# A change to a kernel

A Trainium2 kernel in Tile for eight cores. Each change is traced through the code before it is run; then its result is given, and at the end why.

## The inputs

From the reference program:

~~~python
kernel_name = 'mk_vit_tower_d1_tok_img1024_r4_c116bf'
~~~

The reference program's inputs, by name, type and shape, before any split over the cores:

~~~text
x: bfloat16 [64, 3, 64, 64]
L0_tok_W: bfloat16 [256, 768]
L0_tok_b: bfloat16 [256]
L0_tok_pos_emb: bfloat16 [16, 256]
L0_attn_W_q: bfloat16 [256, 256]
L0_attn_W_dkv: bfloat16 [256, 64]
L0_attn_W_uk: bfloat16 [64, 256]
L0_attn_W_uv: bfloat16 [64, 256]
L0_attn_W_o: bfloat16 [256, 256]
L0_attn_ln_gamma: bfloat16 [64]
L0_attn_ln_beta: bfloat16 [64]
L0_ffn_gate_w: bfloat16 [8, 256]
L0_ffn_gate_bias: bfloat16 [8]
L0_ffn_w1: bfloat16 [8, 256, 256]
L0_ffn_w3: bfloat16 [8, 256, 256]
L0_ffn_w2: bfloat16 [8, 256, 256]
L0_ffn_sw1: bfloat16 [512, 256]
L0_ffn_sw3: bfloat16 [512, 256]
L0_ffn_sw2: bfloat16 [256, 512]
~~~

## The kernel

This version passes the check below.

~~~python
from contextlib import ExitStack
import numpy as np
import ml_dtypes
import concourse.tile as tile
from concourse import mybir
from concourse.replica_groups import PhysicalAddress, get_dma_mask_from_physical, logical_to_physical_core_id
BF = mybir.dt.bfloat16
F32 = mybir.dt.float32
AF = mybir.ActivationFunctionType
ALU = mybir.AluOpType
AX = mybir.AxisListType
ALL = ("core_a", "core_b", "hbm")
GROUP = [list(range(8))]
def input_shard_spec():
    return {
        "x": (ALL, None, None, None),
        "L0_ffn_w1": (ALL, None, None),
        "L0_ffn_w3": (ALL, None, None),
        "L0_ffn_w2": (ALL, None, None),
        "L0_ffn_sw1": (ALL, None),
        "L0_ffn_sw3": (ALL, None),
        "L0_ffn_sw2": (ALL, None),
    }
def host_constants():
    p = np.arange(128)
    posel = np.zeros((32, 128))
    posel[:16] = np.arange(16)[:, None] == p[None, :] % 16
    posel[16] = 1.0
    causal = np.zeros((32, 64))
    kk = np.arange(64) % 16
    causal[:16] = np.where(kk[None, :] <= np.arange(16)[:, None], 0.0, -1e30)
    cb = np.concatenate([posel, causal], axis=1).astype(ml_dtypes.bfloat16)
    half = 8
    inv = 1.0 / 10000.0 ** (np.arange(half) / half)
    d = p % 16
    ang = np.arange(16)[None, :] * inv[d % half][:, None]
    cos = np.cos(ang)
    sin = np.sin(ang) * np.where(d < half, -1.0, 1.0)[:, None]
    parity = ((p[:, None] // 16) % 2) == np.arange(2)[None, :]
    cf = np.concatenate([cos, sin, parity], axis=1).astype(np.float32)
    return cb, cf
def kernel(tc: tile.TileContext, ins: dict, outs: list) -> None:
    nc = tc.nc
    out = outs[0]
    cb_h, cf_h = host_constants()
    cb_d = nc.inline_tensor(cb_h, name="const_bf")
    cf_d = nc.inline_tensor(cf_h, name="const_f32")
    V, A, P, mm = nc.vector, nc.scalar, nc.gpsimd, nc.tensor.matmul
    ENG = mybir.EngineType
    with (
        tc.sbuf_pool(name="sb", bufs=1) as sb,
        tc.sbuf_pool(name="wk", bufs=2) as wk,
        tc.psum_pool(name="ph", bufs=1) as ph,
        tc.manual_schedule(engines={ENG.PE, ENG.DVE, ENG.Activation, ENG.Pool}),
    ):
        def T(shape, name, dt=BF):
            return sb.tile(shape, dt, name=name)
        def ps_t(shape):
            return pm.tile(shape, BF, name="tp", tag="mm")
        def ps_m(shape=(128, 512)):
            return pm.tile(list(shape), F32, name="mm", tag="mm")
        stage = ExitStack()
        late = tc.psum_pool(name="pm1", bufs=3)
        pm1 = late.__enter__()
        pm = pm0 = stage.enter_context(tc.psum_pool(name="pm0", bufs=4))
        cb = T([32, 192], "cb")
        ident_t = T([128, 128], "ident")
        identf = T([128, 128], "identf", F32)
        cf = T([128, 34], "cf", F32)
        eps = T([128, 1], "eps", F32)
        wz = T([128, 512], "wz")
        xs = T([96, 16, 4, 16], "xs")
        pb = T([17, 256], "pb")
        wq = T([128, 2, 256], "wq")
        wd = T([128, 2, 64], "wd")
        wukv = T([64, 2, 256], "wukv")
        wo = T([128, 2, 256], "wo")
        gb = T([64, 2], "gb")
        gw = T([8, 256], "gw")
        gbias = T([128, 8], "gbias")
        s13 = T([128, 256], "s13")
        s2 = T([32, 512], "s2")
        dma, dmc = nc.sync.dma_start, nc.gpsimd.dma_start
        V.memset(wz[:], 0.0)
        V.memset(eps[:], 1e-5)
        avg = T([128, 128], "avg")
        V.memset(avg[:], 1.0 / 256)
        VE = T([128, 8, 2, 2, 16], "VE")
        E = T([128, 2, 288], "E")
        V.memset(VE[:], 0.0)
        V.memset(E[:], 0.0)
        OE = T([128, 2, 32], "OE")
        V.memset(OE[:], 0.0)
        for i in range(2):
            V.memset(OE[:, i, i * 16:(i + 1) * 16], 1.0)
        navg = T([128, 128], "navg")
        V.memset(navg[:], -1.0 / 256)
        ya = T([128, 7, 256], "ya")
        V.memset(ya[:], 0.0)
        cen = T([128, 128], "cen")
        wT = T([128, 6, 256], "wT")
        mine = [T([128, 512], "mine%d" % i) for i in range(3)] + [T([128, 128], "mine3")]
        A.preload_act_table_set("natural_log_exp_and_others")
        dmc(out=cb[:], in_=cb_d[:, :])
        P.memset(ident_t[:], 1.0)
        P.affine_select(out=ident_t[:], in_=ident_t[:], pattern=[[-1, 128]], compare_op=ALU.is_equal, fill=0.0, base=0, channel_multiplier=1)
        dmc(out=pb[0:16, :], in_=ins["L0_tok_pos_emb"][:, :])
        dmc(out=pb[16:17, :], in_=ins["L0_tok_b"][:].unsqueeze(0))
        dmc(out=wd[:], in_=ins["L0_attn_W_dkv"].rearrange("(a p) f -> p a f", p=128))
        dma(out=xs[:], in_=ins["x"].rearrange("b c (ph i) (pw j) -> (b c ph) i pw j", i=16, j=16))
        nc.sync.dma_start_transpose(out=wT[:], in_=ins["L0_tok_W"][:, :])
        dma(out=wq[:], in_=ins["L0_attn_W_q"].rearrange("(a p) f -> p a f", p=128))
        wtr = lambda m, n: nc.sync.dma_start_transpose(out=m[:].rearrange("p (k o) -> p k o", k=2), in_=ins["L0_ffn_" + n].rearrange("e o i -> (e o) i"))
        dma(out=gw[:], in_=ins["L0_ffn_gate_w"][:, :])
        wtr(mine[0], "w1")
        dma(out=s13[0:64, :], in_=ins["L0_ffn_sw1"][:, :])
        dma(out=s13[64:128, :], in_=ins["L0_ffn_sw3"][:, :])
        dma(out=s2[:], in_=ins["L0_ffn_sw2"][:, :])
        wtr(mine[1], "w3")
        wtr(mine[2], "w2")
        dma(out=wukv[:, 1, :], in_=ins["L0_attn_W_uv"][:, :])
        dma(out=wo[:], in_=ins["L0_attn_W_o"].rearrange("(a p) f -> p a f", p=128))
        dma(out=gbias[:], in_=ins["L0_ffn_gate_bias"][:].unsqueeze(0).to_broadcast([128, 8]))
        dmc(out=wukv[:, 0, :], in_=ins["L0_attn_W_uk"][:, :])
        wqr = T([128, 2, 256], "wqr")
        wukr = T([64, 256], "wukr")
        q4 = lambda t: t.rearrange("p (h s d) -> p h s d", s=2, d=8)
        dmc(out=gb[:, 0:1], in_=ins["L0_attn_ln_gamma"][:].unsqueeze(1))
        dmc(out=gb[:, 1:2], in_=ins["L0_attn_ln_beta"][:].unsqueeze(1))
        dmc(out=cf[:], in_=cf_d[:, :])
        for s in range(2):
            P.tensor_copy(q4(wukr[:])[:, :, s, :], q4(wukv[:, 0, :])[:, :, 1 - s, :])
        for k in range(2):
            for s in range(2):
                P.tensor_copy(q4(wqr[:, k, :])[:, :, s, :], q4(wq[:, k, :])[:, :, 1 - s, :])
        gbf = T([64, 2], "gbf", F32)
        ident = ident_t[:]
        posel = cb[0:17, 0:128]
        selq = cb[0:16, 0:128]
        causal = cb[0:16, 128:192]
        cs = cf[:, 0:32].rearrange("p (r t) -> p r t", r=2)
        par = cf[:, 32:34]
        def bank():
            return pm1.tile([128, 512], F32, name="mm", tag="mm")
        def warm(n, w=None, cols=128):
            w = bank() if w is None else w
            for _ in range(n):
                mm(w[:, 0:cols], lhsT=wz[:, 0:128], rhs=wz[:, 0:cols], start=True, stop=True)
        w0 = bank()
        warm(20, w0)
        xq = T([96, 4, 16, 16], "xq")
        xT_p = [ps_t([128, 3, 4, 8, 4]) for _ in range(2)]
        for ih in range(2):
            V.tensor_copy(xq[:].rearrange("p w i j -> p i w j")[:, ih * 8:ih * 8 + 8], xs[:, ih * 8:ih * 8 + 8])
            for pw in range(4):
                nc.tensor.transpose(xT_p[ih][:, :, pw].rearrange("p c b h -> p b c h"),
                                    xq[:, pw, ih * 8:(ih + 1) * 8, :].rearrange("p i j -> p (i j)"), ident[0:96, 0:96])
        xT = [T([128, 3, 32, 4], "xT%d" % i) for i in range(2)]
        for e, i in ((V.tensor_copy, 0), (A.copy, 1)):
            e(xT[i][:], xT_p[i][:].rearrange("p c w b h -> p c (b h) w"))
        h = ph.tile([128, 256], F32, name="h")
        def hmm(kt):
            mm(h[:], lhsT=xT[kt % 2][:, kt // 2].rearrange("p a b -> p (a b)"), rhs=wT[:, kt], start=kt == 0, stop=kt == 5, skip_group_check=True)
        f2 = lambda t: t.rearrange("p a b -> p (a b)")
        warm(3, w0)
        V.tensor_tensor(out=cen[:], in0=ident, in1=navg[:], op=ALU.add)
        V.tensor_copy(identf[:], ident)
        for kt in (0, 2, 4):
            hmm(kt)
        mm(h[:], lhsT=posel, rhs=pb[:], start=False, stop=False, skip_group_check=True)
        for kt in (1, 3, 5):
            hmm(kt)
        rw, mn = T([128, 2], "rw"), T([128, 2], "mn")
        with nc.allow_low_precision("row sums for centring"):
            V.tensor_reduce(out=rw[:], in_=wd[:], axis=AX.X, op=ALU.add)
        ad_p = ps_m()
        for o, w in ((slice(0, 64), wd[:]), (slice(64, 65), rw[:].unsqueeze(2))):
            for k in range(2):
                mm(ad_p[:, o], lhsT=navg[:], rhs=w[:, k], start=k == 0, stop=k == 1)
        nad = T([128, 64], "nad")
        V.tensor_copy(nad[:], ad_p[:, 0:64])
        V.tensor_scalar(out=mn[:], in0=rw[:], scalar1=ad_p[:, 64:65], scalar2=-1.0 / 64, op0=ALU.add, op1=ALU.mult)
        def stats(src):
            st = wk.tile([128, 6], F32, name="st", tag="st")
            mv = wk.tile([128, 2], F32, name="mv", tag="mv")
            V.bn_stats(out=st[:], in_=src)
            V.bn_aggr(out=mv[:], in_=st[:])
            return mv
        mine_s = T([128, 4, 64], "mine_s")
        gwT = T([128, 2, 8], "gwT")
        hb = T([128, 256], "hb")
        A.copy(hb[:], h[:])
        st1, stl, mv1, mvl = T([128, 6], "st1", F32), T([128, 6], "stl", F32), T([128, 2], "mv1", F32), T([128, 2], "mvl", F32)
        va, rs1, rsl = T([128, 2], "va", F32), T([128, 1], "rs1", F32), T([128, 1], "rsl", F32)
        l2 = T([128, 2], "l2", F32)
        V.bn_stats(out=st1[:], in_=hb[:])
        warm(6, w0)
        hb_p = ps_t([128, 2, 128])
        for k in range(2):
            nc.tensor.transpose(hb_p[:, k], hb[:, k * 128:(k + 1) * 128], ident)
        hbT = T([128, 2, 128], "hbT")
        V.tensor_copy(hbT[:], hb_p[:])
        V.bn_aggr(out=mv1[:], in_=st1[:])
        V.tensor_scalar(out=va[:, 0:1], in0=mv1[:, 1:2], scalar1=1e-5, scalar2=None, op0=ALU.add)
        V.tensor_scalar(out=va[:, 1:2], in0=va[:, 0:1], scalar1=1e-5, scalar2=None, op0=ALU.mult)
        A.activation(out=l2[:, 0:1], in_=va[:, 0:1], func=AF.Ln)
        A.activation(out=rs1[:], in_=l2[:, 0:1], func=AF.Exp, scale=-0.5)
        warm(4, w0)
        hc_p = ps_m()
        lat = ps_m()
        for k in range(2):
            for j, w in enumerate((wd[:, k, :], nad[:], mn[:, k:k + 1].to_broadcast([128, 64]))):
                mm(lat[:, 0:64], lhsT=hbT[:, k], rhs=w, start=k + j == 0, stop=k + j == 3)
        for k in range(2):
            for j in range(2):
                mm(hc_p[:, k * 128:(k + 1) * 128], lhsT=(cen if j == k else navg)[:], rhs=hbT[:, j], start=j == 0, stop=j == 1)
        hcT = T([128, 2, 128], "hcT")
        A.copy(f2(hcT[:]), hc_p[:, 0:256])
        t_p = pm1.tile([128, 512], BF, name="tp", tag="mm")
        for k in range(2):
            nc.tensor.transpose(t_p[:, k * 128:(k + 1) * 128], s13[:, k * 128:(k + 1) * 128], ident)
        for k in range(2):
            nc.tensor.transpose(t_p[:, 256 + k * 8:264 + k * 8], gw[:, k * 128:(k + 1) * 128], ident[0:8, 0:8])
        for k in range(4):
            nc.tensor.transpose(t_p[:, 272 + k * 32:304 + k * 32], s2[:, k * 128:(k + 1) * 128], ident[0:32, 0:32])
        V.bn_stats(out=stl[:], in_=lat[:, 0:64])
        V.bn_aggr(out=mvl[:], in_=stl[:])
        A.activation(out=l2[:, 1:2], in_=mvl[:, 1:2], func=AF.Ln, bias=va[:, 1:2])
        A.activation(out=rsl[:], in_=l2[:, 1:2], func=AF.Exp, scale=-0.5)
        A.copy(f2(gwT[:]), t_p[:, 256:272])
        latn = T([128, 64], "latn")
        A.activation(out=latn[:], in_=lat[:, 0:64], func=AF.Copy, scale=rsl[:])
        A.copy(f2(mine_s[:]), t_p[:, 0:256])
        A.copy(mine[3][:], t_p[:, 272:400])
        P.tensor_copy(gbf[:], gb[:])
        wkg = T([64, 2, 256], "wkg")
        for r, w in enumerate((wukv[:, 0, :], wukr[:])):
            P.tensor_scalar(out=wkg[:, r], in0=w, scalar1=gbf[:, 0:1], scalar2=None, op0=ALU.mult)
        rs_p = ps_m()
        mm(rs_p[:, 0:128], lhsT=rs1[:].to_broadcast([128, 128]), rhs=identf[:], start=True, stop=True)
        q_p = [ps_m(), ps_m()]
        for r, w in enumerate((wq, wqr)):
            for hg in range(2):
                o = hg * 128
                for k in range(2):
                    mm(q_p[r][:, o:o + 128], lhsT=w[:, k, hg * 128:(hg + 1) * 128], rhs=hcT[:, k], start=k == 0, stop=k == 1)
        ev1, ev3, ev2 = [T([128, 8, 512], "ev%d" % i) for i in range(3)]
        evs2 = T([128, 8, 128], "evs2")
        every_s = T([128, 4, 8, 64], "every_s")
        parts = [(e[:], m[:], "R p f -> S p R f") for e, m in zip((ev1, ev3, evs2, ev2), (mine[0], mine[1], mine[3], mine[2]))]
        parts.insert(0, (every_s[:], mine_s[:], "R p k i -> S p k R i"))
        tq = T([128, 2, 2, 128], "tq")
        v3 = lambda t: t.rearrange("p (a t) -> p a t", t=16)
        v4 = lambda t: t.rearrange("p (r a t) -> p r a t", r=2, t=16)
        bcs = lambda n: cs.unsqueeze(2).to_broadcast([128, 2, n, 16])
        qv = [t[:, 0:256].rearrange("p (g t) -> p g t", g=2) for t in q_p]
        bc1 = lambda r: csq[:, r].rearrange("p b t -> p (b t)").unsqueeze(1).to_broadcast([128, 2, 128])
        csq = T([128, 2, 8, 16], "csq", F32)
        V.tensor_tensor(out=csq[:], in0=rs_p[:, 0:128].rearrange("p (b t) -> p b t", t=16).unsqueeze(1).to_broadcast([128, 2, 8, 16]),
                        in1=cs.unsqueeze(2).to_broadcast([128, 2, 8, 16]), op=ALU.mult)
        warm(4, w0)
        w1 = pm.tile([128, 512], F32, name="mm", tag="mm")
        pm = pm1
        l_p = ps_t([64, 128])
        nc.tensor.transpose(l_p[:], latn[:], ident)
        latT, latV = T([64, 128], "latT"), T([64, 128], "latV")
        qT = T([128, 256], "qT")
        A.copy(latT[:], l_p[:])
        A.activation(out=latV[:], in_=l_p[:], func=AF.Identity, scale=gbf[:, 0:1], bias=gbf[:, 1:2])
        for r in range(2):
            V.tensor_tensor(out=tq[:, r], in0=qv[r], in1=bc1(r), op=ALU.mult)
        V.tensor_tensor(out=qT[:], in0=tq[:, 0].rearrange("p g t -> p (g t)"), in1=tq[:, 1].rearrange("p g t -> p (g t)"), op=ALU.add)
        k_p = [ps_m(), ps_m()]
        for j in range(2):
            for hg in range(2):
                for r, w in enumerate((wukv[:, 0, :], wukr[:])):
                    rows = slice(hg * 128, hg * 128 + 128)
                    lw, rw_ = (wkg[:, r, rows], latT[:]) if j else (w[:, rows], gb[:, 1:2].to_broadcast([64, 128]))
                    mm(k_p[hg][:, r * 128:r * 128 + 128], lhsT=lw, rhs=rw_, start=j + r == 0, stop=j == 1, skip_group_check=True)
        warm(7, w1)
        v_p = ps_m()
        mm(v_p[:, 0:256], lhsT=latV[:], rhs=wukv[:, 1, :], start=True, stop=True)
        QE = T([128, 16, 2, 16], "QE")
        for i in range(2):
            A.activation(out=QE[:, :, i, :], in_=v3(qT[:]), func=AF.Copy, scale=par[:, i:i + 1])
        for i in range(2):
            A.copy(VE[:, :, i, i, :], v_p[:, 0:256].rearrange("p (g i t) -> p g i t", i=2, t=16)[:, :, i, :])
        tk = T([128, 2, 2, 128], "tk")
        kT = T([128, 2, 8, 16], "kT")
        kv = [t[:, 0:256].rearrange("p (r a t) -> p r a t", r=2, t=16) for t in k_p]
        for hg in range(2):
            V.tensor_tensor(out=tk[:, :, hg].rearrange("p r (a t) -> p r a t", t=16), in0=kv[hg], in1=bcs(8), op=ALU.mult)
        for hg in range(2):
            V.tensor_tensor(out=kT[:, hg].rearrange("p b t -> p (b t)"), in0=tk[:, 0, hg], in1=tk[:, 1, hg], op=ALU.add)
        stage.close()
        pq = stage.enter_context(tc.psum_pool(name="pq1", bufs=1))
        S = pq.tile([128, 4, 512], F32, name="S", tag="quad")
        for hp in range(4):
            mm(S[:, hp, 0:64], lhsT=selq, rhs=causal, start=True, stop=False, skip_group_check=True)
        mx = T([128, 2, 4, 2], "mx", F32)
        sm = T([128, 2, 4, 2, 16], "sm", F32)
        PX = T([128, 2, 2, 4, 32], "PX")
        bk = lambda t: t.unsqueeze(3).to_broadcast([128, 4, 2, 16])
        Sv = [S[:, :, hg * 32:hg * 32 + 32].rearrange("p c (g k) -> p c g k", k=16) for hg in range(2)]
        HG = range(2)
        for hg in HG:
            for b in range(8):
                for hp in range(4):
                    r, c, o = 32 * hp, 32 * (b // 2), hg * 32 + (b % 2) * 16
                    mm(S[c:c + 32, hp, o:o + 16], lhsT=QE[r:r + 32, hg * 8 + b].rearrange("p i t -> p (i t)"), rhs=kT[r:r + 32, hg, b, :],
                       start=False, stop=True, tile_position=(r, c), skip_group_check=True)
        for hg in HG:
            V.tensor_reduce(out=mx[:, hg], in_=Sv[hg], axis=AX.X, op=ALU.max)
        for hg in HG:
            V.tensor_tensor(out=sm[:, hg], in0=Sv[hg], in1=bk(mx[:, hg]), op=ALU.subtract)
            dst = E[:, hg].rearrange("p (i s) -> p i s", i=2)[:, :, 0:128].rearrange("p i (c z k) -> p c i z k", z=2, k=16)[:, :, :, 0]
            A.activation(out=dst, in_=sm[:, hg], func=AF.Exp, scale=0.25)
        with tc.collective(replica_groups=GROUP, shared_outs=[p[0] for p in parts], sems=5) as cc:
            incs = [cc.remote_dma_broadcast_einops(o, m, remote_sem=r, repeat=pat) for (o, m, pat), r in zip(parts, cc.sems)]
            for (o, m, pat), r, n in zip(parts, cc.sems, incs):
                cc.wait_inc(r, n, acquire=[o])
        warm(12)
        for hg in HG:
            V.transpose(out=PX[:, hg].rearrange("p i c t -> p (i c t)"), in_=E[:, hg, 0:256])
        o_p = pq.tile([128, 4, 512], F32, name="o_p", tag="quad")
        oT = [T([128, 4, 32], "oT%d" % i) for i in range(2)]
        oS = [T([128, 4, 32], "oS%d" % i, F32) for i in range(2)]
        def av(hg):
            for i in range(2):
                for hp in range(4):
                    for j in range(4):
                        r, c, o = 32 * j, 32 * hp, hg * 32
                        mm(o_p[c:c + 32, j, o:o + 32], lhsT=VE[r:r + 32, hg * 4 + hp, i].rearrange("p i t -> p (i t)"),
                           rhs=PX[r:r + 32, hg, :, hp, i * 16:(i + 1) * 16], start=i == 0, stop=i == 1, tile_position=(r, c), skip_group_check=True)
        av(0)
        for i in range(2):
            for hp in range(4):
                for j in range(4):
                    r, c = 32 * j, 32 * hp
                    mm(o_p[c:c + 32, j, 64:128], lhsT=OE[r:r + 32, i], rhs=PX[r:r + 32, :, :, hp, i * 16:(i + 1) * 16],
                       start=i == 0, stop=i == 1, tile_position=(r, c), skip_group_check=True)
        av(1)
        for hg in HG:
            A.activation(out=oS[hg][:], in_=o_p[:, :, 64 + hg * 32:96 + hg * 32], func=AF.Ln)
        for hg in HG:
            A.activation(out=oS[hg][:], in_=oS[hg][:], func=AF.Exp, scale=-1.0)
        for hg in HG:
            V.tensor_tensor(out=oT[hg][:], in0=o_p[:, :, hg * 32:hg * 32 + 32], in1=oS[hg][:], op=ALU.mult)
        for hg in HG:
            mm(h[:], lhsT=oT[hg][:].rearrange("p j t -> p (j t)"), rhs=wo[:, hg, :], start=False, stop=hg == 1, skip_group_check=True)
        stage.close()
        pf = stage.enter_context(tc.psum_pool(name="pf", bufs=1))
        mv2 = stats(h[:])
        warm(14)
        hc = T([128, 2, 256], "hc")
        rsb, rs2, ls2 = T([128, 2], "rsb"), T([128, 1], "rs2", F32), T([128, 1], "ls2", F32)
        for k in range(2):
            o = slice(k * 128, k * 128 + 128)
            V.tensor_tensor(out=hc[:, 0, o], in0=h[:, o], in1=mv2[:, 0:1].to_broadcast([128, 128]), op=ALU.subtract)
        A.activation(out=ls2[:], in_=mv2[:, 1:2], func=AF.Ln, bias=eps[:])
        A.activation(out=rsb[:, 0:1], in_=ls2[:], func=AF.Exp, scale=-0.5)
        A.activation(out=rs2[:], in_=ls2[:], func=AF.Exp, scale=-0.5)
        V.tensor_tensor(out=rsb[:, 1:2], in0=rs2[:], in1=rsb[:, 0:1], op=ALU.subtract)
        V.scalar_tensor_tensor(out=hc[:, 1], in0=h[:], scalar=mv2[:, 0:1], in1=hc[:, 0], op0=ALU.subtract, op1=ALU.subtract)
        hc_p = [ps_t([128, 2, 128])]
        for k in range(2):
            nc.tensor.transpose(hc_p[0][:, k], hc[:, 0, k * 128:(k + 1) * 128], ident)
        rB = ps_m()
        for n in range(2):
            mm(rB[:, 0:128], lhsT=rsb[:, n:n + 1].to_broadcast([128, 128]), rhs=ident, start=n == 0, stop=n == 1)
        hc_p.append(ps_t([128, 2, 128]))
        for k in range(2):
            nc.tensor.transpose(hc_p[1][:, k], hc[:, 1, k * 128:(k + 1) * 128], ident)
        x2T = T([128, 2, 128], "x2T")
        hcs = T([128, 2, 2, 128], "hcs")
        for k in range(2):
            A.copy(hcs[:, 0, k], hc_p[0][:, k])
        A.preload_act_table_set("silu_and_others")
        for k in range(2):
            V.tensor_tensor(out=x2T[:, k], in0=hcs[:, 0, k], in1=rB[:, 0:128], op=ALU.mult)
        V.tensor_copy(hcs[:, 1], hc_p[1][:])
        rsh = T([128, 1], "rsh", F32)
        V.tensor_scalar(out=rsh[:], in0=rs2[:], scalar1=0.5, scalar2=None, op0=ALU.mult)
        fa = [[pf.tile([128, 512], F32, name="f%d%d" % (i, j)) for j in range(2)] for i in range(2)]
        hu = [T([128, 512], "hu%d" % c) for c in range(5)]
        hg_ = [T([128, 512], "hg%d" % c) for c in range(4)] + [hu[4]]
        us = [T([128, 512], "us%d" % c) for c in range(5)]
        GB = [T([128, 4, 128], "GB%d" % i) for i in range(2)]
        slot = {0: 1, 1: 2, 2: 0, 3: 2}
        def ab4(half, parts=(0, 1)):
            for k in range(2):
                for which in parts:
                    for j in range(2):
                        blk, o = 2 * half + j, which * 256 + j * 128
                        lw = every_s[:, k * 2 + which, 2 * blk:2 * blk + 2, :].rearrange("p r i -> p (r i)")
                        mm(fa[0][half][:, o:o + 128], lhsT=lw, rhs=x2T[:, k, :], start=k + which + j == 0, stop=k == 1, skip_group_check=True)
        def silu4(half):
            A.activation(out=us[4][:, half * 256:half * 256 + 256], in_=fa[0][half][:, 0:256], func=AF.Silu)
        def prod4(half):
            o = slice(half * 256, half * 256 + 256)
            V.tensor_tensor(out=hu[4][:, o], in0=us[4][:, o], in1=fa[0][half][:, 256:512], op=ALU.mult)
        def ab(c, parts=(0, 1)):
            for which in parts:
                for blk in range(4):
                    for k in range(2):
                        o = k * 256 + (blk % 2) * 128
                        lw = (ev1, ev3)[which][:, 2 * c + blk // 2, o:o + 128]
                        mm(fa[slot[c]][which][:, blk * 128:(blk + 1) * 128], lhsT=lw, rhs=x2T[:, k, :], start=k == 0, stop=k == 1)
        def silu(c):
            A.activation(out=us[c][:], in_=fa[slot[c]][0][:], func=AF.Silu)
        def prod(c):
            V.tensor_tensor(out=hu[c][:], in0=us[c][:], in1=fa[slot[c]][1][:], op=ALU.mult)
        def gate(c, eng):
            e4 = lambda t: t.rearrange("p (e i t) -> p e i t", e=2, i=2)
            eng.tensor_tensor(out=e4(hg_[c][:]), in0=e4(hu[c][:]), in1=GB[c // 2][:, (c % 2) * 2:(c % 2) * 2 + 2, :].unsqueeze(2).to_broadcast([128, 2, 2, 128]), op=ALU.mult)
        def w2(c, half=None):
            for blk in range(4):
                k = (blk % 2) * 256
                if c == 4:
                    rw, o = evs2[:, :, blk * 32:(blk + 1) * 32], h[:].rearrange("p (r d) -> p r d", r=8)
                elif half is None:
                    rw, o = ev2[:, 2 * c + blk // 2, k:k + 256], h[:]
                else:
                    rw = ev2[:, 2 * c + blk // 2, k + half * 128:k + half * 128 + 128]
                    o = h[:, 128:256] if half else fa[0][0][:, 0:128]
                mm(o, lhsT=hg_[c][:, blk * 128:(blk + 1) * 128], rhs=rw, start=half == 0 and c == 1 and blk == 0, stop=blk == 3, skip_group_check=True)
        def gates():
            for e in range(8):
                for r in (0, 64):
                    mm(fa[1][r // 64][:, e * 64:(e + 1) * 64], lhsT=G[r:r + 64, e:e + 1].to_broadcast([64, 128]), rhs=ident[r:r + 64, r:r + 64],
                       start=True, stop=True, tile_position=(r, 0), skip_group_check=True)
            for j in range(2):
                for r in range(2):
                    A.copy(GB[j][:, :, r * 64:(r + 1) * 64], fa[1][r][:, j * 256:(j + 1) * 256].rearrange("p (e t) -> p e t", e=4))
        ab4(0)
        lg = ps_m()
        for n in range(2):
            for k in range(2):
                mm(lg[:, 0:8], lhsT=hcs[:, n, k], rhs=gwT[:, k, :], start=n + k == 0, stop=n + k == 2)
        silu4(0)
        ab4(1)
        R = lambda n, w=8: T([128, w], n, F32)
        lm, ls, th, de, ex, sg, sbi, top, G = R("lm", 1), R("ls"), R("th"), R("de"), R("ex"), R("sg"), R("sbi"), R("top"), T([128, 8], "G")
        se, re = R("se", 1), R("re", 1)
        V.tensor_reduce(out=lm[:], in_=lg[:, 0:8], axis=AX.X, op=ALU.max)
        V.tensor_scalar(out=ls[:], in0=lg[:, 0:8], scalar1=lm[:], scalar2=None, op0=ALU.subtract)
        A.activation(out=th[:], in_=ls[:], func=AF.Tanh, scale=rsh[:])
        silu4(1)
        ab(0)
        silu(0)
        ub = T([128, 512], "ub")
        A.copy(ub[:], fa[1][1][:])
        V.tensor_scalar(out=de[:], in0=th[:], scalar1=-1.0, scalar2=1.0, op0=ALU.mult, op1=ALU.add)
        V.reciprocal(de[:], de[:])
        prod4(0)
        V.scalar_tensor_tensor(out=ex[:], in0=th[:], scalar=1.0, in1=de[:], op0=ALU.add, op1=ALU.mult)
        V.tensor_reduce(out=se[:], in_=ex[:], axis=AX.X, op=ALU.add)
        prod4(1)
        fa.append([bank(), bank()])
        ab(1)
        silu(1)
        V.scalar_tensor_tensor(out=sbi[:], in0=gbias[:], scalar=se[:], in1=ex[:], op0=ALU.mult, op1=ALU.add)
        V.reciprocal(re[:], se[:])
        V.max(out=top[:], in_=sbi[:])
        V.tensor_scalar(out=sg[:], in0=ex[:], scalar1=re[:], scalar2=None, op0=ALU.mult)
        V.scalar_tensor_tensor(out=G[:], in0=sbi[:], scalar=top[:, 1:2], in1=sg[:], op0=ALU.is_ge, op1=ALU.mult)
        V.tensor_tensor(out=hu[0][:], in0=us[0][:], in1=ub[:], op=ALU.mult)
        ab(2, (0,))
        silu(2)
        ab(2, (1,))
        gates()
        prod(1)
        w2(4)
        ab(3)
        prod(2)
        gate(0, V)
        silu(3)
        w2(0)
        hA = T([128, 128], "hA", F32)
        y = T([128, 256], "y")
        A.copy(hA[:], h[:, 0:128])
        gate(1, V)
        gate(2, V)
        prod(3)
        gate(3, V)
        w2(1, 0)
        w2(2, 0)
        w2(1, 1)
        w2(2, 1)
        w2(3, 0)
        V.tensor_tensor(out=y[:, 0:128], in0=fa[0][0][:, 0:128], in1=hA[:], op=ALU.add)
        w2(3, 1)
        A.copy(y[:, 128:256], h[:, 128:256])
        for m in mine:
            P.memset(m[0:1, 0:1], 0.0)
        P.memset(mine_s[0:1, 0:1, 0:1], 0.0)
        rows = out.rearrange("b t d -> (b t) d").rearrange("(r p) d -> p r d", p=128)
        nc.sync.dma_start(out=rows[:, 0], in_=y[:])
        with tc.collective(replica_groups=GROUP, shared_outs=[ya[:]], sems=1) as cc:
            for arm in tc.SwitchCoreId([ENG.Pool], n=128):
                rank = arm.logical % 8
                chip = [logical_to_physical_core_id(arm.logical - rank + r, arm.node_id_4, trn_type="TRN2") for r in range(8)]
                masks = [get_dma_mask_from_physical(src, chip[0]) for src in chip]
                if rank == 0:
                    cc.wait_entry_barrier(synchronizes=[ya[:]])
                    cc.wait_inc(cc.sems[0], sum(m.bit_count() for m in masks[1:]), acquire=[ya[:]])
                else:
                    pa = PhysicalAddress.from_phys(chip[0])
                    cc.remote_dma(ya[:, rank - 1], y[:], remote_sem=cc.sems[0], pid=pa.pnc, routing_id=pa.rid,
                                  dma_engine_mask=masks[rank])
        nc.sync.dma_start(out=rows[:, 1:8], in_=ya[:])
        stage.close()
        late.__exit__(None, None, None)
~~~

## The check

Each version is built for the chip and then run in the instruction-level simulator with its race detector on. The run must end, and the outputs must be finite and agree with the reference within bounds. A version can fail by a data race, a semaphore race, a deadlock, NaN or inf, wrong values, a read of memory that it has not written, or a refusal by the build. The simulator fills memory that was never written with NaN and refuses most reads of bytes that still belong to an earlier tile. Tile gives a tile its slot at its first write; tiles of one tag take their slots in the order in which the code first writes them, while other ready work may be reordered; a deadlock over slots is found when the kernel is built.

## Change 1, to the kernel above

~~~diff
--- before.py
+++ after.py
@@ -95,8 +95,9 @@
             V.memset(OE[:, i, i * 16:(i + 1) * 16], 1.0)
         navg = T([128, 128], "navg")
         V.memset(navg[:], -1.0 / 256)
-        ya = T([128, 7, 256], "ya")
-        V.memset(ya[:], 0.0)
+        ya = [T([128, 7, 128], "ya%d" % i) for i in range(2)]
+        for t in ya:
+            V.memset(t[:], 0.0)
         cen = T([128, 128], "cen")
         wT = T([128, 6, 256], "wT")
         mine = [T([128, 512], "mine%d" % i) for i in range(3)] + [T([128, 128], "mine3")]
@@ -221,8 +222,6 @@
             nc.tensor.transpose(t_p[:, k * 128:(k + 1) * 128], s13[:, k * 128:(k + 1) * 128], ident)
         for k in range(2):
             nc.tensor.transpose(t_p[:, 256 + k * 8:264 + k * 8], gw[:, k * 128:(k + 1) * 128], ident[0:8, 0:8])
-        for k in range(4):
-            nc.tensor.transpose(t_p[:, 272 + k * 32:304 + k * 32], s2[:, k * 128:(k + 1) * 128], ident[0:32, 0:32])
         V.bn_stats(out=stl[:], in_=lat[:, 0:64])
         V.bn_aggr(out=mvl[:], in_=stl[:])
         A.activation(out=l2[:, 1:2], in_=mvl[:, 1:2], func=AF.Ln, bias=va[:, 1:2])
@@ -244,6 +243,8 @@
                 o = hg * 128
                 for k in range(2):
                     mm(q_p[r][:, o:o + 128], lhsT=w[:, k, hg * 128:(hg + 1) * 128], rhs=hcT[:, k], start=k == 0, stop=k == 1)
+            for k in range(2 * r, 2 * r + 2):
+                nc.tensor.transpose(t_p[:, 272 + k * 32:304 + k * 32], s2[:, k * 128:(k + 1) * 128], ident[0:32, 0:32])
         ev1, ev3, ev2 = [T([128, 8, 512], "ev%d" % i) for i in range(3)]
         evs2 = T([128, 8, 128], "evs2")
         every_s = T([128, 4, 8, 64], "every_s")
@@ -351,7 +352,7 @@
         stage.close()
         pf = stage.enter_context(tc.psum_pool(name="pf", bufs=1))
         mv2 = stats(h[:])
-        warm(14)
+        warm(12)
         hc = T([128, 2, 256], "hc")
         rsb, rs2, ls2 = T([128, 2], "rsb"), T([128, 1], "rs2", F32), T([128, 1], "ls2", F32)
         for k in range(2):
@@ -368,6 +369,7 @@
         rB = ps_m()
         for n in range(2):
             mm(rB[:, 0:128], lhsT=rsb[:, n:n + 1].to_broadcast([128, 128]), rhs=ident, start=n == 0, stop=n == 1)
+        warm(2)
         hc_p.append(ps_t([128, 2, 128]))
         for k in range(2):
             nc.tensor.transpose(hc_p[1][:, k], hc[:, 1, k * 128:(k + 1) * 128], ident)
@@ -423,15 +425,15 @@
                 else:
                     rw = ev2[:, 2 * c + blk // 2, k + half * 128:k + half * 128 + 128]
                     o = h[:, 128:256] if half else fa[0][0][:, 0:128]
-                mm(o, lhsT=hg_[c][:, blk * 128:(blk + 1) * 128], rhs=rw, start=half == 0 and c == 1 and blk == 0, stop=blk == 3, skip_group_check=True)
+                mm(o, lhsT=hg_[c][:, blk * 128:(blk + 1) * 128], rhs=rw, start=half == 0 and c == 0 and blk == 0, stop=blk == 3, skip_group_check=True)
         def gates():
             for e in range(8):
                 for r in (0, 64):
                     mm(fa[1][r // 64][:, e * 64:(e + 1) * 64], lhsT=G[r:r + 64, e:e + 1].to_broadcast([64, 128]), rhs=ident[r:r + 64, r:r + 64],
                        start=True, stop=True, tile_position=(r, 0), skip_group_check=True)
-            for j in range(2):
-                for r in range(2):
-                    A.copy(GB[j][:, :, r * 64:(r + 1) * 64], fa[1][r][:, j * 256:(j + 1) * 256].rearrange("p (e t) -> p e t", e=4))
+        def gate_copies(j):
+            for r in range(2):
+                A.copy(GB[j][:, :, r * 64:(r + 1) * 64], fa[1][r][:, j * 256:(j + 1) * 256].rearrange("p (e t) -> p e t", e=4))
         ab4(0)
         lg = ps_m()
         for n in range(2):
@@ -469,45 +471,49 @@
         silu(2)
         ab(2, (1,))
         gates()
+        gate_copies(0)
         prod(1)
+        ab(3)
+        silu(3)
+        gate_copies(1)
         w2(4)
-        ab(3)
+        hA = T([128, 128], "hA", F32)
+        y = [T([128, 128], "y%d" % i) for i in range(2)]
+        A.copy(hA[:], h[:, 0:128])
         prod(2)
         gate(0, V)
-        silu(3)
-        w2(0)
-        hA = T([128, 128], "hA", F32)
-        y = T([128, 256], "y")
-        A.copy(hA[:], h[:, 0:128])
         gate(1, V)
+        prod(3)
         gate(2, V)
-        prod(3)
         gate(3, V)
-        w2(1, 0)
-        w2(2, 0)
-        w2(1, 1)
+        for c, half in ((0, 0), (1, 0), (0, 1), (1, 1), (2, 0), (3, 0)):
+            w2(c, half)
+        V.tensor_tensor(out=y[0][:], in0=fa[0][0][:, 0:128], in1=hA[:], op=ALU.add)
         w2(2, 1)
-        w2(3, 0)
-        V.tensor_tensor(out=y[:, 0:128], in0=fa[0][0][:, 0:128], in1=hA[:], op=ALU.add)
         w2(3, 1)
-        A.copy(y[:, 128:256], h[:, 128:256])
+        A.copy(y[1][:], h[:, 128:256])
         for m in mine:
             P.memset(m[0:1, 0:1], 0.0)
         P.memset(mine_s[0:1, 0:1, 0:1], 0.0)
         rows = out.rearrange("b t d -> (b t) d").rearrange("(r p) d -> p r d", p=128)
-        nc.sync.dma_start(out=rows[:, 0], in_=y[:])
-        with tc.collective(replica_groups=GROUP, shared_outs=[ya[:]], sems=1) as cc:
+        cols = [slice(i * 128, i * 128 + 128) for i in range(2)]
+        with tc.collective(replica_groups=GROUP, shared_outs=[t[:] for t in ya], sems=2) as cc:
             for arm in tc.SwitchCoreId([ENG.Pool], n=128):
                 rank = arm.logical % 8
                 chip = [logical_to_physical_core_id(arm.logical - rank + r, arm.node_id_4, trn_type="TRN2") for r in range(8)]
                 masks = [get_dma_mask_from_physical(src, chip[0]) for src in chip]
                 if rank == 0:
-                    cc.wait_entry_barrier(synchronizes=[ya[:]])
-                    cc.wait_inc(cc.sems[0], sum(m.bit_count() for m in masks[1:]), acquire=[ya[:]])
+                    cc.wait_entry_barrier(synchronizes=[t[:] for t in ya])
+                    for i in range(2):
+                        cc.wait_inc(cc.sems[i], sum(m.bit_count() for m in masks[1:]), acquire=[ya[i][:]])
                 else:
                     pa = PhysicalAddress.from_phys(chip[0])
-                    cc.remote_dma(ya[:, rank - 1], y[:], remote_sem=cc.sems[0], pid=pa.pnc, routing_id=pa.rid,
-                                  dma_engine_mask=masks[rank])
-        nc.sync.dma_start(out=rows[:, 1:8], in_=ya[:])
+                    for i in range(2):
+                        cc.remote_dma(ya[i][:, rank - 1], y[i][:], remote_sem=cc.sems[i], pid=pa.pnc, routing_id=pa.rid,
+                                      dma_engine_mask=masks[rank])
+        for i in range(2):
+            nc.sync.dma_start(out=rows[:, 0, cols[i]], in_=y[i][:])
+        for i in range(2):
+            nc.sync.dma_start(out=rows[:, 1:8, cols[i]], in_=ya[i][:])
         stage.close()
         late.__exit__(None, None, None)
~~~

### Trace

1. Hunks in order.
 - `ya` becomes two [128,7,128] bf16 tiles, both memset by `V`. Bytes per partition are unchanged: 3584 before, 2×1792 after.
 - The four `s2` transposes into `t_p[:, 272:400]` are removed from the `t_p` block.
 - The same four transposes reappear inside the `q_p` loop, two per trip of `r`.
 - `warm(14)` becomes `warm(12)`, and a `warm(2)` is added between `rB` and `hc_p[1]`. This adds one tile of tag "mm" in `pm1` (3 slots).
 - The `start` condition in `w2` moves from `c == 1` to `c == 0`. The gate copies split into `gate_copies(j)`.
 - The tail is reordered: `ab(3)`, `silu(3)`, `w2(4)`, `hA`, the products, the gates, and six halved `w2` calls. `y` splits into two tiles.
 - The collective uses two semaphores, with two remote DMAs per sender. Output rows are written in two column halves.

2. `ya` and its uses. Every later `ya` is indexed: `shared_outs=[t[:] for t in ya]`, `synchronizes=[t[:] for t in ya]`, `ya[i][:, rank - 1]`, `acquire=[ya[i][:]]`, `in_=ya[i][:]`. `ya[i][:, rank - 1]` is [128,128], which matches `y[i][:]`. Rank 1 lands in index 0 and rank 7 in index 6. No old whole-tile name is left over.

3. The moved transposes: who writes `t_p[:, 272:400]`, and who reads it? The reader is `A.copy(mine[3][:], t_p[:, 272:400])`. Does the diff move it? The hunk at old line 221 ends at the `A.activation(out=l2[:, 1:2]` line, and the next hunk starts inside the `q_p` loop. The code between them is unchanged: `rsl`, `A.copy(f2(gwT[:]), t_p[:, 256:272])`, `latn`, `A.copy(f2(mine_s[:]), t_p[:, 0:256])`, `A.copy(mine[3][:], t_p[:, 272:400])`, then `gbf`, `wkg`, `rs_p`, `q_p`. So the copy is still traced before the `q_p` loop.

4. By hand in the new order.
 - The k = 0, 1 transposes of `s13` write columns 0:256, and those of `gw` write 256:272. Nothing has written 272:400.
 - The copy to `mine[3]` then reads 272:400.
 - Only afterwards does r = 0 write k = 0 at 272:304 and k = 1 at 304:336. Then r = 1 writes k = 2 at 336:368 and k = 3 at 368:400.
 - Dependencies are recorded from the access history in the order traced, so the copy sees no earlier writer of those bytes. The later transposes get a write-after-read edge on the copy. The order is therefore forced the wrong way, not merely left open.

5. Could the bytes hold something valid from elsewhere? `t_p` is allocated from `pm1`, where `w0` came first and `t_p` second, out of three slots. `w0` is still in use by the `warm(4, w0)` after `csq`, so `t_p` has its own bank. With `ph` 1, `pm1` 3 and `pm0` 4, all eight banks belong to separate slots, so no earlier tile wrote this one. `w0` writes 128 columns of its own bank only. Do the earlier transposes fill the gap? The Trainium skill's PSUM page says a 2-byte transpose writes pairs as 4-byte words. The counts here, 128 and 8, are even and start on word boundaries, so nothing spills past column 272. The 128 columns 272:400 are therefore unwritten when read.

6. What follows from the read? `mine[3]` is broadcast into `evs2`, which `w2(4)` uses as moving operand into `h`. So what this copy reads feeds the output. The read itself comes first.

7. The added `warm(2)`. The `pm1` order is now the `warm(12)` bank, `hc_p[0]`, `rB`, the `warm(2)` bank, `hc_p[1]`, `lg`. The `warm(2)` bank reuses the `warm(12)` slot. If `hc_p[1]` takes the slot of `hc_p[0]`, PE waits for `A.copy(hcs[:, 0, k], hc_p[0][:, k])`. Those copies need only the first transposes. Earlier ACT work (`rsb`, `rs2`) does not wait on `hc_p[1]`. Even if `lg` takes the `rB` slot, it waits only for the `x2T` products, and these need only `hcs` and `rB`. There is no cycle.

8. `w2` and its banks. `w2(0, 0)` now comes first into `fa[0][0]` with `start` true at blk 0. It clears that bank's bits, and blk 1..3 and c = 1, 2, 3 add to it. The earlier users of `fa[0][0]` are `silu(2)`, which reads it before, and `ab(2)`, which writes it before. Half 1 adds to `h[:, 128:256]` with no start, so those bits stay set. `hA` is copied after `w2(4)`, and half 0 never touches `h[:, 0:128]` again. The sum in `y[0]` is complete, because (3, 0) precedes it.

9. Gates and slot 2. `ab(3)` writes `fa[2]` after `prod(1)` and `silu(1)` have read it. `gate_copies(1)` fills `GB[1]` before `gate(2, V)` and `gate(3, V)`. `hg_[0]` is written by `gate(0, V)` before `w2(0, 0)`. `hu[4]` is complete from `prod4` before `w2(4)`.

10. The collective. Each semaphore receives one DMA per sender, and each wait expects the sum of the mask bit counts for ranks 1..7. That matches its own tile, and no semaphore is shared between tiles. The barrier covers both `ya` tiles. The output DMAs of `y` only read it alongside the remote DMAs.

11. Weighing. The slot reuse, the `w2` start and the split collective all close. The read of `t_p[:, 272:400]` before any write is certain on every schedule, since the traced order pins it. It comes early in the run, before any NaN could reach an output. The forecast is a refused read of unwritten PSUM, with NaN through `mine[3]` as the second possibility.

Verdict before the run: it reads memory that it has not written, or goes out of bounds (chance of passing: 3 in 100).

### Result

The version read memory that it had not written, or went out of bounds.

~~~text
concourse.bass_interp.WorkerFailure: Worker process crashed during simulation: 1 (exit code 1), 2 (exit code 1), 3 (exit code 1), 4 (exit code 1), 5 (exit code 1), 6 (exit code 1), 7 (exit code 1), 8 (exit code 1)
Worker 1 raised RuntimeError: Attempt to read data for psum tensor tp_294 (id: 9) accessed memory that's uninitialized
(The other workers' errors are in this exception's `raised`, and on stderr.)
~~~

## Trying a fix

Steps 3 to 5 found this fault: `tp_294` is `t_p`, and the uninitialized read is `A.copy(mine[3][:], t_p[:, 272:400])`. A repair must trace this copy after all four moved transposes; placing it behind the `q_p` loop keeps their interleaving.

~~~diff
--- before.py
+++ after.py
@@ -231,5 +231,4 @@
         A.activation(out=latn[:], in_=lat[:, 0:64], func=AF.Copy, scale=rsl[:])
         A.copy(f2(mine_s[:]), t_p[:, 0:256])
-        A.copy(mine[3][:], t_p[:, 272:400])
         P.tensor_copy(gbf[:], gb[:])
         wkg = T([64, 2, 256], "wkg")
@@ -246,4 +245,5 @@
             for k in range(2 * r, 2 * r + 2):
                 nc.tensor.transpose(t_p[:, 272 + k * 32:304 + k * 32], s2[:, k * 128:(k + 1) * 128], ident[0:32, 0:32])
+        A.copy(mine[3][:], t_p[:, 272:400])
         ev1, ev3, ev2 = [T([128, 8, 512], "ev%d" % i) for i in range(3)]
         evs2 = T([128, 8, 128], "evs2")
~~~

The copy now follows the writers of all 128 columns and still precedes the broadcast of `mine[3]`. The `t_p` slot stays live longer, but `k_p[1]`, its next user, comes after the copy on the page. The transposes may wait for the `mine_s` copy, which needs nothing from the `q_p` loop, so no cycle forms. The remaining risk is a fault in the split collective or reordered tail that the early refusal hid. Chance of passing: 90 in 100.

The patched version passed the check.

The pass confirms that, with the copy behind the loop, no read of unwritten memory is left, and that the split collective and reordered tail hold in the simulator; the patched version was not run on a chip. The patch cures the fault and keeps all of the change. It gives up the copy's earlier place in the traced order, ahead of the moved transposes. Any place after the loop and before the first write of `k_p[1]`, which takes the `t_p` slot, would also put the copy behind its writers; just before `A.copy(latT[:], l_p[:])` is such a place. This was not run.

## Why change 1 failed

Tile draws dependencies from the accesses in traced order, so a read placed before its writer gets no edge from it; the writer waits for the read instead. That comes from the language's rules, and the refusal from the checker's tracking of written PSUM. Before the change, all four `s2` transposes stood ahead of the copy.

A chip would be harmed too. By the Trainium skill's PSUM page, data persists across executes, so the copy would take stale contents and the output would be wrong. This is not run.

The trace in hindsight. The forecast was right. Steps 3 and 4 decided it, and they hold. Step 1 miscounts in "six halved `w2` calls": the loop makes six, and `w2(2, 1)` and `w2(3, 1)` after it make eight. Step 8's list of the earlier users of `fa[0][0]` is incomplete: `ab4(0)`, `silu4(0)` and `prod4(0)` use that bank too, before `ab(2)`. Neither slip touches the verdict. The patched version keeps the `warm(2)`, `w2` and collective changes, so its pass bears out the conclusions of steps 7 to 10 for the simulator.

To carry over. When writes to a tile, or to part of one, are moved later in a Tile kernel, find every read that needs the values they write and check that it is still traced after the moved writes; otherwise the dependency turns round.
